# Graph attention with residual norm: double-buffered residual tile, and a reordered end-of-head evacuation and normalisation schedule

A Trainium2 kernel in raw Bass, reviewed for correctness before it was run.

## The reference

~~~python
import numpy as np
import jax
import jax.numpy as jnp
def _softmax(x, axis=-1):
    return jax.nn.softmax(x, axis=axis)
def _gelu(x):
    return jax.nn.gelu(x, approximate=True)
def _silu(x):
    return jax.nn.silu(x)
def _sigmoid(x):
    return jax.nn.sigmoid(x)
def _layernorm(x, axis=-1, eps=1e-5):
    m = jnp.mean(x, axis=axis, keepdims=True)
    v = jnp.var(x, axis=axis, keepdims=True)
    return (x - m) / jnp.sqrt(v + eps)
def _scatter_add(tgt, idx, src, axis=0):
    return tgt.at[idx].add(src)
def _segment_sum(src, seg, n):
    return jax.ops.segment_sum(src, seg, n)
kernel_name = 'mk_adj_resnorm_d1_adj_256_2992c4'
def setup_inputs(seed: int = 0):
    np.random.seed(seed)
    _w = jnp.asarray
    def _rec_inputs():
        import jax
        import jax.numpy as jnp
        _gk = jax.random.key(seed)
        x = -0.000929 + 1 * jax.random.normal(jax.random.fold_in(_gk, 1), (8192, 256), jnp.float32)
        _a = jax.random.bernoulli(jax.random.fold_in(_gk, 2), 0.000976562, (8192, 8192))
        _a = jnp.logical_or(_a, jnp.swapaxes(_a, -1, -2))
        _a = jnp.logical_or(_a, jnp.eye(8192, dtype=bool))
        adj = _a.astype(jnp.int32)
        return x, adj
    x, adj = _rec_inputs()
    def _L0_gnn_setup():
        import jax, jax.numpy as jnp
        import numpy as np
        N = 4096
        IN_F = 256
        OUT_F = 64
        HEADS = 4
        NEG_SLOPE = 0.2
        key = jax.random.key(seed)
        k1, k2, k3, k4 = jax.random.split(key, 4)
        x = jax.random.normal(k1, (N, IN_F), dtype=jnp.float32)
        W = jax.random.normal(k2, (HEADS, IN_F, OUT_F), dtype=jnp.float32) * (1.0 / np.sqrt(IN_F))
        a = jax.random.normal(k3, (HEADS, 2 * OUT_F), dtype=jnp.float32) * (1.0 / np.sqrt(2 * OUT_F))
        adj_matrix = jax.random.randint(k4, (N, N), 0, 2, dtype=jnp.int32)
        return {'x': x, 'W': W, 'a': a, 'adj_matrix': adj_matrix}
    _L0_gnn_all = _L0_gnn_setup()
    _L0_gnn_in = {k: v for k, v in _L0_gnn_all.items() if k in ('W', 'a', )}
    del _L0_gnn_all
    return {
        "x": x,
        "adj": adj,
        "L0_gnn_W": _L0_gnn_in["W"],
        "L0_gnn_a": _L0_gnn_in["a"],
    }
def reference(x, adj, L0_gnn_W, L0_gnn_a):
    import jax
    import jax.numpy as jnp
    def _L0_gnn_ref(x, W, a, adj_matrix):
        import jax, jax.numpy as jnp
        import numpy as np
        N = 4096
        IN_F = 256
        OUT_F = 64
        HEADS = 4
        NEG_SLOPE = 0.2
        heads, in_f, out_f = W.shape
        n = x.shape[0]
        xt = jnp.einsum('ni,hio->hno', x, W)
        src = jnp.einsum('hnf,hf->hn', xt, a[:, :out_f])
        dst = jnp.einsum('hnf,hf->hn', xt, a[:, out_f:])
        e = jax.nn.leaky_relu(src[:, :, None] + dst[:, None, :], NEG_SLOPE)
        mask = (adj_matrix > 0)[None, :, :]
        e = jnp.where(mask, e, -jnp.inf)
        attention = jax.nn.softmax(e, axis=2)
        h_prime = jnp.einsum('hij,hjf->hif', attention, xt)
        return h_prime.transpose(1, 0, 2).reshape(n, heads * out_f)
    x = _layernorm(x + _L0_gnn_ref(x, L0_gnn_W, L0_gnn_a, adj), axis=-1)
    return x
_drawn_inputs = setup_inputs
def setup_inputs(seed=0):
    import zlib
    import numpy as np
    out = dict(_drawn_inputs(seed))
    spreads = {}
    factors = {}
    for name, (base, spread) in spreads.items():
        noise = np.random.default_rng([zlib.crc32(name.encode()), seed]).standard_normal(out[name].shape)
        drawn = base * np.exp(spread * noise) if base else spread * noise
        out[name] = jnp.asarray(drawn.astype(out[name].dtype))
    for name, factor in factors.items():
        out[name] = (out[name] * factor).astype(out[name].dtype)
    return out
~~~

## The kernel before

This version passed the check below.

~~~python
import concourse.bass as bass
from concourse import mybir
from contextlib import ExitStack
def gat_residual_norm(nc: bass.Bass, x: bass.AP, adj: bass.AP, W: bass.AP, a: bass.AP, out: bass.AP):
    fp32 = mybir.dt.float32
    fp16 = mybir.dt.float16
    fp8 = mybir.dt.float8e5
    fp8e4 = mybir.dt.float8e4
    u32 = mybir.dt.uint32
    i32 = mybir.dt.int32
    i8 = mybir.dt.int8
    u8 = mybir.dt.uint8
    ALU = mybir.AluOpType
    ACT = mybir.ActivationFunctionType
    AX = mybir.AxisListType
    PE = [mybir.EngineType.PE]
    RMAX = bass.bass_isa.ReduceOp.max
    P = 128
    N, F = x.shape
    H, _, O = W.shape
    B = 4
    T = 8
    CW = B * P
    RW = T * P
    NG = N // CW
    NC = N // RW
    NP = NC * H
    R = N // P
    KF = F // P
    VO = O + 1
    HV = 4 * VO
    SV = B * HV
    WX = F + 2 * H
    NB = 4
    UN = 2 * NG
    HALF = NG // 2
    SLOPE = 0.2
    EPS = 1e-5
    LOW = 2.0 ** 14
    EDGE = (0x40404040, 0x04040404)
    assert N % RW == 0 and F == KF * P and H == 4 and H * O == F and NG % NB == 0
    ctx = ExitStack()
    with ctx:
        def sb(name, shape, dt):
            return ctx.enter_context(nc.sbuf_tensor(name, shape, dt))
        def sem(name):
            return ctx.enter_context(nc.semaphore(name))
        AT = sb("AT", [P, NG, B, 2, P], u32)
        raw = sb("raw", [P, 4, B, CW], i32)
        nat = sb("nat", [P, 2, CW, B], u8)
        d_all = sb("d_all", [P, R, H], fp32)
        ab = sb("ab", [P, R, H, 2], fp32)
        ident = sb("ident", [P, P], fp32)
        mx = sb("mx", [P, H], fp32)
        M = sb("M", [P, H], fp32)
        rden = sb("rden", [P, T], fp32)
        stats = sb("stats", [P, T, 6], fp32)
        mv = sb("mv", [P, T, 2], fp32)
        rstd = sb("rstd", [P, T], fp32)
        half = sb("half", [P, T], fp32)
        shift = sb("shift", [P, T], fp32)
        big = sb("big", [P, 24144], fp32)
        def words(start, n):
            return big[:, start:start + n]
        Vr = words(0, 8320).bitcast(fp16)
        sgn = words(8320, 4096).bitcast(i8).rearrange("p (n b i) -> p n b i", n=NB, b=B)
        y = words(12416, 2048).rearrange("p (t f) -> p t f", t=T)
        u = words(14464, 1040).rearrange("p (q v) -> p q v", v=VO)
        neg = words(16384, 4096).bitcast(fp8).rearrange("p (n b i) -> p n b i", n=NB, b=B)
        srow = words(20544, 2048).rearrange("p (n i) -> p n i", n=2)
        xt = words(0, R * F).rearrange("p (r h o) -> p r h o", h=H, o=O)
        Vst = [words(16384 + n * 2080, 2080).bitcast(fp16).rearrange("p (h b v) -> p h b v", h=H, b=B) for n in range(2)]
        Wx = words(20544, KF * WX).rearrange("p (k n) -> p k n", k=KF)
        aB = words(21072, H * 2 * O).rearrange("p (h n) -> p h n", h=H)
        prod = words(21584, KF * F).rearrange("p (k h o) -> p k h o", k=KF, h=H)
        sT = words(22096, H * P)[0:R, :].rearrange("r (h p) -> r h p", h=H)
        s_all, dM, tM, tN, tP, e2 = [words(22608 + n * R * H, R * H).rearrange("p (r h) -> p r h", h=H) for n in range(6)]
        e1 = dM
        late = AT[:, HALF:NG].rearrange("p g b s i -> p (g b s i)").bitcast(fp32)
        xg = [late[:, n * B * F:(n + 1) * B * F].rearrange("p (b f) -> p b f", b=B) for n in range(2)]
        xT = [late[:, (2 + n) * B * F:(3 + n) * B * F].rearrange("p (k b q) -> p k b q", k=KF, b=B) for n in range(2)]
        UW = B * H * VO
        U1 = [late[:, n * UW:(n + 1) * UW].rearrange("p (h b v) -> p h b v", b=B, h=H) for n in range(2)]
        U2 = [late[:, (2 + n) * UW:(3 + n) * UW].rearrange("p (h b v) -> p h b v", b=B, h=H) for n in range(2)]
        acc = ctx.enter_context(nc.psum_tensor("acc", [P, 6, 512], fp32))
        tp = ctx.enter_context(nc.psum_tensor("tp", [P, 2, 512], fp32))
        s_dram = nc.dram_tensor("s_rows", [H, N], fp32, kind="Internal").ap()
        v_dram = nc.dram_tensor("v_parts", [H, NG, P, SV], fp16, kind="Internal").ap()
        w_in = sem("w_in")
        a_in = sem("a_in")
        x_in = [sem("x_in0"), sem("x_in1")]
        ident_set = sem("ident_set")
        prod_done = sem("prod_done")
        wx_done = sem("wx_done")
        xTp_done = sem("xTp_done")
        xT_done = sem("xT_done")
        xt_done = sem("xt_done")
        xt_kept = sem("xt_kept")
        mx_done = sem("mx_done")
        M_done = sem("M_done")
        exp_in = sem("exp_in")
        exp_done = sem("exp_done")
        nd_done = sem("nd_done")
        scaled = sem("scaled")
        sTp_done = sem("sTp_done")
        sT_done = sem("sT_done")
        s_out = sem("s_out")
        U1_done = sem("U1_done")
        U2_done = sem("U2_done")
        hi_done = sem("hi_done")
        lo_done = sem("lo_done")
        v_out = [sem("v_out0"), sem("v_out1")]
        v_in = [sem(f"v_in{g}") for g in range(NG)]
        raw_in = [sem(f"raw_in{k}") for k in range(4)]
        conv_done = sem("conv_done")
        tp_done = sem("tp_done")
        at_done = sem("at_done")
        row_in = [sem("row_in0"), sem("row_in1")]
        cmp_done = sem("cmp_done")
        sgn_done = sem("sgn_done")
        pos_done = sem("pos_done")
        neg_done = sem("neg_done")
        sums_done = sem("sums_done")
        part_done = sem("part_done")
        low_done = sem("low_done")
        u_done = sem("u_done")
        wu_done = sem("wu_done")
        join_done = sem("join_done")
        rden_done = sem("rden_done")
        tr_done = sem("tr_done")
        added = sem("added")
        res_in = sem("res_in")
        stats_done = sem("stats_done")
        mv_done = sem("mv_done")
        pow_done = sem("pow_done")
        shift_done = sem("shift_done")
        norm_done = sem("norm_done")
        out_done = sem("out_done")
        pe_passed = sem("pe_passed")
        pool_passed = sem("pool_passed")
        dve_passed = sem("dve_passed")
        block = ctx.enter_context(nc.Block())
        adj_v = adj.rearrange("(c p t) (g w) -> c g p t w", p=P, t=B, w=CW)
        x_v = x.rearrange("(g b p) f -> g p b f", p=P, b=B)
        res_v = x.rearrange("(c t p) f -> c p t f", p=P, t=T)
        out_v = out.rearrange("(c t p) f -> c p t f", p=P, t=T)
        s_v = s_dram.rearrange("h (c w) -> h c w", w=RW)
        sgnu = sgn.bitcast(u8)
        pos = sgn.bitcast(fp8)
        natw = [nat[:, n].rearrange("p w t -> p (w t)").bitcast(fp32) for n in range(2)]
        dflat = d_all[:, :, :].rearrange("p r h -> p (r h)")
        def word(t, n):
            return t[:, n].rearrange("p b i -> p (b i)").bitcast(u32)
        def edges(g):
            return AT[:, g].rearrange("p b s i -> p (b s i)")
        def xt_of(g):
            return xt[:, bass.ds(g * B, B)].rearrange("p b h o -> p h b o")
        def e_row(e, g):
            return e[:, bass.ds(g * B, B), :].rearrange("p b h -> p h b")
        def e_of(e, g):
            return e_row(e, g).unsqueeze(3).broadcast_to([P, H, B, O])
        def V_part(n, part):
            return Vst[n].rearrange("p h b v -> p (h b) v")[:, :, part * VO:(part + 1) * VO]
        def rows_of(U):
            return U.rearrange("p h b v -> p (h b) v")
        def slot(t, cd):
            q = t * 2 + cd
            return q // 3, (q % 3) * 2 * VO
        PIECES = ((0, 6), (6, 12), (12, 15), (15, 16))
        PART_OF_ROWS = (0, 0, 0, 1, 1, 1, 2, 2)
        def acc_piece(piece, part):
            q0, q1 = PIECES[piece]
            n = min(3, q1 - q0)
            v = acc[:, q0 // 3:(q1 + 2) // 3, 0:n * 2 * VO].rearrange("p k (s n) -> p k s n", s=n)
            return v[:, :, :, part * VO:(part + 1) * VO]
        def u_piece(piece):
            q0, q1 = PIECES[piece]
            n = min(3, q1 - q0)
            return u[:, q0:q1, :].rearrange("p (k s) v -> p k s v", s=n)
        def scalar_blocks(g):
            return B - g % 2
        def made_at(first, s):
            if not first:
                return [s // 2] if s % 2 == 0 else []
            if s < NG:
                return [k - UN for k in range(NG, UN) if (k - NG) * 2 // 3 == s]
            return [k for k in range(UN) if k * 3 // 2 == s - NG]
        def kept_at(first, after_first, s):
            if first:
                return [k for z in range(max(0, s - 2), s - 1) for k in made_at(True, z)]
            if s < 3:
                return [k - UN for z in range(s + 4 * NG - (2 if after_first else 3), s + 4 * NG - (1 if after_first else 2))
                        if z < 4 * NG for k in made_at(after_first, z)]
            return made_at(False, s - 3)
        @block.sync
        def _(sp):
            for k in range(KF):
                sp.dma_start(Wx[:, k, 0:F].rearrange("p (h o) -> p h o", h=H),
                             W[:, k * P:(k + 1) * P, :].rearrange("h p o -> p h o")).then_inc(w_in, 16)
            sp.dma_start(aB, a.rearrange("(q h) n -> q h n", q=1).broadcast_to([P, H, 2 * O])).then_inc(a_in, 16)
            def load(c, u):
                sp.wait_ge(conv_done, c * UN + u + 1)
                sp.dma_start(raw[:, u % 4], adj_v[2 * c + u % 2, u // 2]).then_inc(raw_in[u % 4], 16)
            with sp.Fori(0, NG // 4) as i:
                for n in range(4):
                    sp.wait_ge(xTp_done, 4 * i + n + 1)
                    sp.dma_start(xg[n % 2], x_v[4 * i + n]).then_inc(x_in[n % 2], 16)
                    sp.wait_ge(conv_done, 4 * i + n + 1)
                    sp.dma_start(raw[:, n], adj_v[n % 2, 2 * i + n // 2]).then_inc(raw_in[n], 16)
            for k in range(NG, NG + 4):
                load(0, k)
            def load_rows(c, h):
                sp.dma_start(srow[:, h % 2, :], s_v[h, c].partition_broadcast(P)).then_inc(row_in[h % 2], 16)
            def load_V(h, g):
                sp.dma_start(Vr[:, g * SV:(g + 1) * SV], v_dram[h, g]).then_inc(v_in[g], 16)
            sp.wait_ge(s_out, 16)
            load_rows(0, 0)
            with sp.Fori(0, HALF) as i:
                for n in range(2):
                    sp.wait_ge(lo_done, 2 * i + n + 3)
                    sp.dma_start(v_dram[:, 2 * i + n].rearrange("h p v -> p h v"),
                                 Vst[n].rearrange("p h b v -> p h (b v)")).then_inc(v_out[n], 16)
            sp.wait_ge(lo_done, NG + 2)
            sp.wait_ge(U2_done, 2 * NG)
            sp.wait_ge(hi_done, 2 * NG)
            for g in range(NG):
                sp.wait_ge(v_out[g % 2], 16 * (g // 2 + 2))
                load_V(0, g)
            def chunk(c, first=False, more=2):
                for h in range(H):
                    for g in range(NG):
                        s = h * NG + g
                        z = s - 2
                        if not (first and z < 0) and not (more == 0 and h == H - 1 and g >= 2):
                            sp.wait_ge(sums_done, 4 * NG * c + z + 5)
                            load_V((z // NG + 1) % H, z % NG)
                        if g == 3 and h < H - 1:
                            load_rows(c, h + 1)
                        if g == 3 and h == H - 1 and more:
                            load_rows(c + 1, 0)
                        for k in made_at(first, s):
                            ahead = (k + 4) // UN + 1
                            if ahead <= more:
                                load(c + ahead, (k + 4) % UN)
            chunk(0, first=True)
            with sp.Fori(1, NC - 2) as c:
                chunk(c)
            chunk(NC - 2, more=1)
            chunk(NC - 1, more=0)
        @block.gpsimd
        def _(pool):
            nc.gpsimd.memset(ident[:, :], 0.0).then_inc(ident_set, 1)
            pool.wait_ge(ident_set, 1)
            nc.gpsimd.affine_select(out=ident[:, :], in_=ident[:, :], compare_op=ALU.not_equal, fill=1.0,
                                    base=0, pattern=[[-1, P]], channel_multiplier=1).then_inc(ident_set, 1)
            nc.gpsimd.memset(half[:, :], -0.5).then_inc(ident_set, 1)
            pool.wait_ge(mx_done, 1)
            nc.gpsimd.partition_all_reduce(M[:, :], mx[:, :], P, RMAX).then_inc(M_done, 1)
            with pool.Fori(0, NG // 2) as i:
                for n in range(2):
                    g = 2 * i + n
                    pool.wait_ge(scaled, 2)
                    pool.wait_ge(lo_done, g + 1)
                    nc.gpsimd.tensor_tensor(out=U2[n][:, :, :, 0:O], in0=xt_of(g), in1=e_of(e2, g),
                                            op=ALU.mult).then_inc(U2_done, 1)
                    nc.gpsimd.tensor_copy(U2[n][:, :, :, O], e_row(e2, g)).then_inc(U2_done, 1)
            def load_res(c):
                pool.dma_start(y[:, :, :], res_v[c]).then_inc(res_in, 16)
            def deviation(c):
                pool.wait_ge(mv_done, c + 1)
                pool.sem_inc(pool_passed, 1)
                nc.gpsimd.tensor_scalar(rstd[:, :], mv[:, :, 1], EPS, None, ALU.add).then_inc(pow_done, 1)
                pool.wait_ge(pow_done, 2 * c + 1)
                nc.gpsimd.tensor_tensor(out=rstd[:, :], in0=rstd[:, :], in1=half[:, :], op=ALU.pow).then_inc(pow_done, 1)
                nc.gpsimd.tensor_scalar(shift[:, :], mv[:, :, 0], -1.0, None, ALU.mult).then_inc(shift_done, 1)
                pool.wait_ge(pow_done, 2 * c + 2)
                pool.wait_ge(shift_done, 2 * c + 1)
                nc.gpsimd.tensor_tensor(out=shift[:, :], in0=shift[:, :], in1=rstd[:, :], op=ALU.mult).then_inc(shift_done, 1)
            def store(c):
                pool.wait_ge(norm_done, T * c + T)
                pool.dma_start(out_v[c], y[:, :, :]).then_inc(out_done, 16)
            pool.wait_ge(lo_done, NG + 2)
            pool.wait_ge(U2_done, 2 * NG)
            load_res(0)
            def chunk(c):
                deviation(c - 1)
                store(c - 1)
                pool.wait_ge(out_done, 16 * c)
                load_res(c)
            with pool.Fori(1, NC) as c:
                chunk(c)
            deviation(NC - 1)
            store(NC - 1)
            pool.wait_ge(out_done, 16 * NC)
        @block.scalar
        def _(act):
            with act.Fori(0, NG // 2) as i:
                for n in range(2):
                    g = 2 * i + n
                    act.wait_ge(xTp_done, g + 3)
                    act.wait_ge(xt_done, g + 1)
                    nc.scalar.activation(xT[n].rearrange("p k b q -> p (k b q)"),
                                         acc[:, 0:2, :].rearrange("p k n -> p (k n)"), ACT.Copy).then_inc(xT_done, 1)
            act.wait_ge(sTp_done, 1)
            act.wait_ge(wx_done, 2)
            nc.scalar.activation(sT.rearrange("r h p -> r (h p)"), acc[0:R, 0, 0:H * P], ACT.Copy).then_inc(sT_done, 1)
            act.wait_ge(sT_done, 1)
            act.dma_start(s_dram.rearrange("h (r p) -> r h p", p=P), sT).then_inc(s_out, 16)
            act.wait_ge(exp_in, 4)
            nc.scalar.activation(e2, dM, ACT.Exp, scale=SLOPE).then_inc(exp_done, 1)
            act.wait_ge(exp_done, 1)
            nc.scalar.activation(e1, dM, ACT.Exp).then_inc(exp_done, 1)
            nc.scalar.activation(ab[:, :, :, 0], tN, ACT.Exp).then_inc(exp_done, 1)
            nc.scalar.activation(ab[:, :, :, 1], tP, ACT.Exp).then_inc(exp_done, 1)
            act.sem_inc(v_out[0], 16)
            act.sem_inc(v_out[1], 16)
            with act.Fori(0, NG // 2) as i:
                for n in range(2):
                    g = 2 * i + n
                    act.wait_ge(U1_done, 2 * g + 2)
                    act.wait_ge(U2_done, 2 * g + 2)
                    act.wait_ge(v_out[n], 16 * i + 16)
                    nc.scalar.activation(V_part(n, 0), rows_of(U1[n]), ACT.Copy, scale=1.0 / LOW).then_inc(hi_done, 1)
                    nc.scalar.activation(V_part(n, 2), rows_of(U2[n]), ACT.Copy, scale=1.0 / LOW).then_inc(hi_done, 1)
            def sign(g, h, b):
                r = (g * B + b) * H + h
                return nc.scalar.activation(sgn[:, g % NB, b, :], srow[:, h % 2, :], ACT.Sign,
                                            bias=dflat[:, r:r + 1], scale=-1.0)
            def low(p, part):
                if part < 2:
                    act.wait_ge(part_done, 2 * p + part + 1)
                else:
                    act.wait_ge(sums_done, (p + 1) * NG + 4)
                if part == 0:
                    act.wait_ge(added, p + 1)
                for piece in ((0,), (1,), (2, 3))[part]:
                    ins = nc.scalar.activation(u_piece(piece), acc_piece(piece, 1), ACT.Copy, scale=1.0 / LOW)
                ins.then_inc(low_done, 1)
            def normalise(c, ts):
                act.wait_ge(shift_done, 2 * c + 2)
                for t in ts:
                    nc.scalar.activation(y[:, t, :], y[:, t, :], ACT.Identity, bias=shift[:, t:t + 1],
                                         scale=rstd[:, t:t + 1]).then_inc(norm_done, 1)
            def chunk(c, first=False):
                for h in range(H):
                    p = c * H + h
                    act.wait_ge(row_in[h % 2], 32 * c + 16 * (h // 2 + 1))
                    for g in range(NG):
                        act.wait_ge(sums_done, p * NG + g + 1)
                        for b in range(scalar_blocks(g)):
                            ins = sign(g, h, b)
                            if b == scalar_blocks(g) - 1:
                                ins.then_inc(sgn_done, 1)
                            if g == 2 and b > 0 and not (first and h == 0):
                                low(p - 1, b - 1)
                        if g in (12, 13, 14, 15) and h == 0 and not first:
                            normalise(c - 1, (2 * g - 24, 2 * g - 23))
            act.wait_ge(nd_done, 1)
            act.wait_ge(lo_done, NG + 2)
            act.wait_ge(U2_done, 2 * NG)
            chunk(0, first=True)
            with act.Fori(1, NC) as c:
                chunk(c)
            for part in range(3):
                low(NP - 1, part)
            normalise(NC - 1, range(T))
        @block.vector
        def _(dve):
            dve.sem_inc(xTp_done, 2)
            dve.sem_inc(xt_done, 2)
            dve.sem_inc(conv_done, 4)
            dve.sem_inc(sums_done, 4)
            dve.sem_inc(neg_done, 4)
            dve.sem_inc(u_done, 3)
            dve.sem_inc(added, 1)
            dve.sem_inc(lo_done, 2)
            dve.sem_inc(xt_kept, 1)
            dve.sem_inc(at_done, 2)
            dve.sem_inc(tp_done, 2)
            dve.sem_inc(xT_done, 1)
            dve.wait_ge(w_in, 16 * KF)
            dve.wait_ge(a_in, 16)
            wv = Wx[:, :, 0:F].rearrange("p k (h o) -> p k h o", h=H)
            for n in range(2):
                for k in range(KF):
                    if n and k == 0:
                        dve.wait_ge(wx_done, 1)
                    nc.vector.tensor_tensor(out=prod[:, k], in0=wv[:, k], in1=aB[:, :, n * O:(n + 1) * O],
                                            op=ALU.mult).then_inc(prod_done, 1)
                dve.wait_ge(prod_done, KF * (n + 1))
                nc.vector.tensor_reduce(Wx[:, :, F + n * H:F + (n + 1) * H], prod, AX.X, ALU.add).then_inc(wx_done, 1)
            def leave(g):
                dve.wait_ge(xt_done, g + 3)
                nc.vector.tensor_copy(xt[:, bass.ds(g * B, B)].rearrange("p b h o -> p b (h o)"), acc[:, 2:2 + B, 0:F])
                nc.vector.tensor_copy(s_all[:, bass.ds(g * B, B), :], acc[:, 2:2 + B, F:F + H])
                nc.vector.tensor_copy(d_all[:, bass.ds(g * B, B), :], acc[:, 2:2 + B, F + H:WX]).then_inc(xt_kept, 1)
            def convert(k, u, plane):
                dve.wait_ge(raw_in[u % 4], 16 * (k // 4) + 16 if isinstance(k, int) else 4 * (k - u % 4) + 16)
                dve.wait_ge(tp_done, k + 1)
                dve.sem_inc(dve_passed, 1)
                to = nat[:, u % 2].rearrange("p (z w) t -> p z t w", z=2)
                of = raw[:, u % 4].rearrange("p t (z w) -> p z t w", z=2)
                if plane == 0:
                    nc.vector.tensor_scalar(to.bitcast(fp8e4), of, 0.0, 1.0, ALU.is_gt, ALU.add, saturate=False).then_inc(conv_done, 1)
                else:
                    nc.vector.tensor_scalar(to, of, 0.0, 59.0, ALU.is_gt, ALU.add).then_inc(conv_done, 1)
            def keep(k, u, plane, fresh=False, n=0, g=0):
                dve.wait_ge(tp_done, k + 3)
                if not fresh:
                    z = (g - u // 2) % NG
                    dve.wait_ge(pos_done if z == 0 else neg_done, n + 1 if z == 0 else n - z + 5)
                to = AT[:, u // 2, :, u % 2, :]
                of = tp[:, u % 2, :].bitcast(u32).rearrange("p (b i) -> p b i", b=B)
                if fresh:
                    nc.vector.tensor_scalar(to, of, EDGE[0], None, ALU.bitwise_and).then_inc(at_done, 1)
                else:
                    nc.vector.scalar_tensor_tensor(out=to, in0=to, scalar=EDGE[1 - plane], in1=of,
                                                   op0=ALU.bitwise_and, op1=ALU.bitwise_or).then_inc(at_done, 1)
            for g in range(NG):
                convert(g, g, 0)
                leave(g)
                if g:
                    keep(g - 1, g - 1, 0, fresh=True)
            dve.wait_ge(xt_kept, NG + 1)
            nc.vector.tensor_reduce(mx[:, :], d_all[:, :, :].rearrange("p r h -> p h r"), AX.X, ALU.max).then_inc(mx_done, 1)
            keep(NG - 1, NG - 1, 0, fresh=True)
            dve.wait_ge(M_done, 1)
            Mb = M[:, :].unsqueeze(1).broadcast_to([P, R, H])
            nc.vector.tensor_tensor(out=dM, in0=d_all[:, :, :], in1=Mb, op=ALU.subtract).then_inc(exp_in, 1)
            nc.vector.tensor_tensor(out=tM, in0=s_all, in1=Mb, op=ALU.add).then_inc(exp_in, 1)
            dve.wait_ge(exp_in, 2)
            nc.vector.tensor_scalar(dflat, dflat, -1.0, None, ALU.mult).then_inc(nd_done, 1)
            nc.vector.tensor_scalar(tN, tM, 1.0 - SLOPE, 0.0, ALU.mult, ALU.min).then_inc(exp_in, 1)
            nc.vector.tensor_scalar(tP, tM, SLOPE - 1.0, 0.0, ALU.mult, ALU.min).then_inc(exp_in, 1)
            dve.wait_ge(exp_done, 4)
            nc.vector.tensor_scalar(e1, e1, LOW, None, ALU.mult).then_inc(scaled, 1)
            nc.vector.tensor_scalar(e2, e2, LOW, None, ALU.mult).then_inc(scaled, 1)
            dve.wait_ge(scaled, 2)
            def table1(g, n):
                nc.vector.tensor_tensor(out=U1[n][:, :, :, 0:O], in0=xt_of(g), in1=e_of(e1, g), op=ALU.mult).then_inc(U1_done, 1)
                nc.vector.tensor_copy(U1[n][:, :, :, O], e_row(e1, g)).then_inc(U1_done, 1)
            def lows(g, n):
                dve.wait_ge(hi_done, 2 * g + 2)
                nc.vector.scalar_tensor_tensor(out=V_part(n, 1), in0=V_part(n, 0), scalar=-LOW, in1=rows_of(U1[n]),
                                               op0=ALU.mult, op1=ALU.add)
                nc.vector.scalar_tensor_tensor(out=V_part(n, 3), in0=V_part(n, 2), scalar=-LOW, in1=rows_of(U2[n]),
                                               op0=ALU.mult, op1=ALU.add).then_inc(lo_done, 1)
            table1(0, 0)
            with dve.Fori(0, HALF - 1) as i:
                table1(2 * i + 1, 1)
                lows(2 * i, 0)
                dve.wait_ge(lo_done, 2 * i + 3)
                table1(2 * i + 2, 0)
                lows(2 * i + 1, 1)
                dve.wait_ge(lo_done, 2 * i + 4)
            table1(NG - 1, 1)
            lows(NG - 2, 0)
            lows(NG - 1, 1)
            dve.wait_ge(lo_done, NG + 2)
            for n in range(2):
                dve.wait_ge(v_out[n], 16 * (HALF + 1))
            def compares(n, g, h):
                dve.wait_ge(sums_done, n + 1)
                for b in range(scalar_blocks(g), B):
                    r = (g * B + b) * H + h
                    ins = nc.vector.tensor_scalar(sgnu[:, g % NB, b, :], srow[:, h % 2, :], dflat[:, r:r + 1], 255.0,
                                                  ALU.is_gt, ALU.mult)
                ins.then_inc(cmp_done, 1)
            def masks_of(n, g, plane, cmps, kept):
                dve.wait_ge(at_done, kept)
                dve.wait_ge(cmp_done, cmps)
                dve.wait_ge(sgn_done, n + 1)
                nc.vector.scalar_tensor_tensor(out=word(sgn, g % NB), in0=word(sgn, g % NB), scalar=EDGE[plane], in1=edges(g),
                                               op0=ALU.bitwise_and, op1=ALU.bitwise_and).then_inc(pos_done, 1)
            def rest_of(n, g, plane, kept):
                dve.wait_ge(at_done, kept)
                dve.wait_ge(sums_done, n + 1)
                dve.wait_ge(pos_done, n + 1)
                nc.vector.scalar_tensor_tensor(out=word(neg, g % NB), in0=edges(g), scalar=EDGE[plane], in1=word(sgn, g % NB),
                                               op0=ALU.bitwise_and, op1=ALU.bitwise_xor).then_inc(neg_done, 1)
            def high(p, part):
                dve.wait_ge(low_done, 3 * p + part + 1)
                for piece in ((0,), (1,), (2, 3))[part]:
                    ins = nc.vector.tensor_tensor(out=u_piece(piece), in0=u_piece(piece), in1=acc_piece(piece, 0), op=ALU.add)
                ins.then_inc(u_done, 1)
            def weigh(p, ec, eh):
                dve.wait_ge(u_done, 3 * p + 6)
                w = ab[:, bass.ds(ec * T, T), eh, :]
                u4 = u.rearrange("p (t c) v -> p t c v", c=2)
                nc.vector.tensor_tensor(out=u4, in0=u4, in1=w.unsqueeze(3).broadcast_to([P, T, 2, VO]),
                                        op=ALU.mult).then_inc(wu_done, 1)
            def join(p):
                dve.wait_ge(wu_done, p + 1)
                u4 = u.rearrange("p (t c) v -> p t c v", c=2)
                nc.vector.tensor_tensor(out=u4[:, :, 0], in0=u4[:, :, 0], in1=u4[:, :, 1], op=ALU.add).then_inc(join_done, 1)
            def inverse(p):
                dve.wait_ge(join_done, p + 1)
                nc.vector.reciprocal(rden[:, :], u.rearrange("p (t c) v -> p t c v", c=2)[:, :, 0, O]).then_inc(rden_done, 1)
            def divide(p):
                dve.wait_ge(rden_done, p + 1)
                u4 = u.rearrange("p (t c) v -> p t c v", c=2)
                nc.vector.tensor_tensor(out=u4[:, :, 1, 0:O], in0=u4[:, :, 0, 0:O],
                                        in1=rden[:, :].unsqueeze(2).broadcast_to([P, T, O]), op=ALU.mult).then_inc(tr_done, 1)
            def add_on(p, ec, eh):
                dve.wait_ge(res_in, 16 * ec + 16)
                dve.wait_ge(tr_done, p + 1)
                u4 = u.rearrange("p (t c) v -> p t c v", c=2)
                yh = y[:, :, eh * O:(eh + 1) * O]
                nc.vector.tensor_tensor(out=yh, in0=yh, in1=u4[:, :, 1, 0:O], op=ALU.add).then_inc(added, 1)
            def moments(c, ts):
                dve.wait_ge(added, 4 * c + 5)
                for t in ts:
                    nc.vector.bn_stats(stats[:, t, :], y[:, t, :]).then_inc(stats_done, 1)
            def spread(c):
                dve.wait_ge(stats_done, T * c + T)
                dve.sem_inc(dve_passed, 1)
                for t in range(T):
                    ins = nc.vector.bn_aggr(mv[:, t, :], stats[:, t, :])
                ins.then_inc(mv_done, 1)
            def chunk(c, plane, first=False, after_first=False, more=True):
                last = [UN * c + 2 * g + 4 for g in range(NG)]
                for h in range(H):
                    dve.wait_ge(row_in[h % 2], 32 * c + 16 * (h // 2 + 1))
                    for g in range(NG):
                        s = h * NG + g
                        n = c * H * NG + s
                        p = c * H + h - 1
                        ec, eh = (c - 1, H - 1) if h == 0 else (c, h - 1)
                        ended = not (first and h == 0)
                        masks_of(n, g, plane, c * H * HALF + h * HALF + (g + 1) // 2, last[g])
                        if g < NG - 1:
                            if scalar_blocks(g + 1) < B:
                                compares(n + 1, g + 1, h)
                        for k in kept_at(first, after_first, s):
                            if k < 0:
                                keep(UN * (c + 1) + k, k + UN, plane, first, n, g)
                                last[(k + UN) // 2] = UN * (c + 1) + k + 3
                            elif more:
                                keep(UN * (c + 1) + k, k, 1 - plane, False, n, g)
                                last[k // 2] = UN * (c + 1) + k + 3
                        if g == 2:
                            rest_of(n, g, plane, last[g])
                        for k in made_at(first, s):
                            if k < 0:
                                convert(UN * (c + 1) + k, k + UN, plane)
                            elif more:
                                convert(UN * (c + 1) + k, k, 1 - plane)
                        if g != 2:
                            rest_of(n, g, plane, last[g])
                        if ended:
                            if g == 2:
                                for part in range(3):
                                    high(p, part)
                            if g == 3:
                                weigh(p, ec, eh)
                            if g == 4:
                                join(p)
                            if g == 5:
                                inverse(p)
                            if g == 6:
                                divide(p)
                            if g == 7:
                                add_on(p, ec, eh)
                        if h == 0 and not first:
                            if g == 8:
                                moments(c - 1, range(0, 4))
                            if g == 9:
                                moments(c - 1, range(4, T))
                            if g == 10:
                                spread(c - 1)
            chunk(0, 0, first=True)
            chunk(1, 1, after_first=True)
            with dve.Fori(1, NC // 2 - 1) as i:
                chunk(2 * i, 0)
                chunk(2 * i + 1, 1)
            chunk(NC - 2, 0)
            chunk(NC - 1, 1, more=False)
            for part in range(3):
                high(NP - 1, part)
            weigh(NP - 1, NC - 1, H - 1)
            join(NP - 1)
            inverse(NP - 1)
            divide(NP - 1)
            add_on(NP - 1, NC - 1, H - 1)
            moments(NC - 1, range(T))
            spread(NC - 1)
        @block.tensor
        def _(pe):
            pe.wait_ge(ident_set, 3)
            def turn_x(g, n, i):
                pe.wait_ge(x_in[n], 16 * i + 16)
                pe.wait_ge(xT_done, g + 1)
                for k in range(KF):
                    for b in range(B):
                        ins = nc.tensor.transpose(acc[:, k, b * P:(b + 1) * P], xg[n][:, b, k * P:(k + 1) * P], ident[:, :])
                ins.then_inc(xTp_done, 1)
            def project(g, n):
                pe.wait_ge(xT_done, g + 2)
                pe.wait_ge(xt_kept, g + 1)
                for b in range(B):
                    for k in range(KF):
                        ins = nc.tensor.matmul(acc[:, 2 + b, 0:WX], xT[n][:, k, b, :], Wx[:, k, :],
                                               start=(k == 0), stop=(k == KF - 1))
                ins.then_inc(xt_done, 1)
            def turn_masks(k, u):
                pe.wait_ge(conv_done, k + 5)
                pe.wait_ge(at_done, k + 1)
                for b in range(B):
                    ins = nc.tensor.transpose(tp[:, u % 2, b * P:(b + 1) * P], natw[u % 2][:, b * P:(b + 1) * P], ident[:, :])
                ins.then_inc(tp_done, 1)
            turn_x(0, 0, 0)
            pe.wait_ge(wx_done, 2)
            with pe.Fori(0, NG // 2 - 1) as i:
                turn_x(2 * i + 1, 1, i)
                project(2 * i, 0)
                turn_masks(2 * i, 0)
                turn_x(2 * i + 2, 0, i + 1)
                project(2 * i + 1, 1)
                turn_masks(2 * i + 1, 1)
            turn_x(NG - 1, 1, NG // 2 - 1)
            project(NG - 2, 0)
            turn_masks(NG - 2, 0)
            project(NG - 1, 1)
            turn_masks(NG - 1, 1)
            pe.wait_ge(xt_kept, NG + 1)
            for h in range(H):
                ins = nc.tensor.transpose(acc[0:R, 0, h * P:(h + 1) * P], s_all[:, :, h], ident[:, :])
            ins.then_inc(sTp_done, 1)
            pe.wait_ge(sT_done, 1)
            def sums(p, g):
                pe.wait_ge(neg_done, p * NG + g + 5)
                pe.wait_ge(v_in[g], 16 * p + 16)
                pe.sem_inc(pe_passed, 1)
                opened = set()
                def add(b, cd, t):
                    m = (pos, neg)[cd]
                    k, o = slot(t, cd)
                    opens = g == 0 and k not in opened
                    opened.add(k)
                    v = g * SV + b * HV + cd * 2 * VO
                    return nc.tensor.matmul(acc[:, k, o:o + 2 * VO], m[:, g % NB, b, t * P:(t + 1) * P], Vr[:, v:v + 2 * VO],
                                            start=opens, stop=False, skip_group_check=True)
                if g in (0, NG - 1):
                    for t in range(T):
                        if g == 0 and t in (0, 3, 6):
                            pe.wait_ge(u_done, 3 * p + PART_OF_ROWS[t] + 1)
                            pe.sem_inc(pe_passed, 1)
                        for b in range(B):
                            for cd in range(2):
                                ins = add(b, cd, t)
                        if g == NG - 1 and t in (2, 5):
                            ins.then_inc(part_done, 1)
                else:
                    for b in range(B):
                        for cd in range(2):
                            for t in range(T):
                                ins = add(b, cd, t)
                ins.then_inc(sums_done, 1)
            def one_pass(p, units):
                for g in range(NG):
                    for k, u in units(g):
                        turn_masks(k, u)
                    sums(p, g)
            for h in range(H):
                one_pass(h, lambda g, h=h: [(UN + k, k % UN) for k in made_at(True, h * NG + g)])
            with nc.Fori(H, NP - H, engines=PE, hint_back_edge=True) as p:
                one_pass(p, lambda g: [((p + H) * HALF + g // 2, g // 2)] if g % 2 == 0 else [])
            with nc.Fori(NP - H, NP, engines=PE, hint_back_edge=True) as p:
                one_pass(p, lambda g: [])
_INS = ['x', 'adj', 'L0_gnn_W', 'L0_gnn_a']
_OUTS = [((8192, 256), 'float32')]
def kernel(**inputs):
    import numpy as _np
    import concourse.bacc as _bacc
    from concourse import mybir as _mybir
    from concourse.bass_utils import run_bass_kernel_spmd as _run
    nc = _bacc.Bacc("TRN2", target_bir_lowering=False, num_devices=1)
    arrays, args = {}, []
    for name in _INS:
        a = _np.ascontiguousarray(inputs[name])
        arrays[f"in_{name}_dram"] = a
        args.append(nc.dram_tensor(f"in_{name}_dram", a.shape, _mybir.dt.from_np(a.dtype), kind="ExternalInput").ap())
    for i, (shape, dtype) in enumerate(_OUTS):
        dt = _mybir.dt.from_np(_np.dtype(dtype))
        args.append(nc.dram_tensor(f"out_{i}_dram", shape, dt, kind="ExternalOutput").ap())
    gat_residual_norm(nc, *args)
    r = _run(nc, [arrays], core_ids=[0])
    return r.results[0]["out_0_dram"]
~~~

## The change

The residual and output tile `y` becomes two buffers, each with its own load semaphore. The rows of a later chunk can then be loaded while an earlier chunk is normalised and stored. The normalise steps on ScalarE are spread one per group over the second head of the next chunk. The PSUM sums of a finished head leave one group earlier, so TensorE can reopen its banks sooner, and the weigh, join, divide and add steps each move up a group.

~~~diff
--- before.py
+++ after.py
@@ -58,14 +58,14 @@
         mv = sb("mv", [P, T, 2], fp32)
         rstd = sb("rstd", [P, T], fp32)
         half = sb("half", [P, T], fp32)
         shift = sb("shift", [P, T], fp32)
-        big = sb("big", [P, 24144], fp32)
+        big = sb("big", [P, 26192], fp32)
         def words(start, n):
             return big[:, start:start + n]
         Vr = words(0, 8320).bitcast(fp16)
         sgn = words(8320, 4096).bitcast(i8).rearrange("p (n b i) -> p n b i", n=NB, b=B)
-        y = words(12416, 2048).rearrange("p (t f) -> p t f", t=T)
+        y = [words(start, 2048).rearrange("p (t f) -> p t f", t=T) for start in (12416, 24144)]
         u = words(14464, 1040).rearrange("p (q v) -> p q v", v=VO)
         neg = words(16384, 4096).bitcast(fp8).rearrange("p (n b i) -> p n b i", n=NB, b=B)
         srow = words(20544, 2048).rearrange("p (n i) -> p n i", n=2)
         xt = words(0, R * F).rearrange("p (r h o) -> p r h o", h=H, o=O)
@@ -128,9 +128,9 @@
         join_done = sem("join_done")
         rden_done = sem("rden_done")
         tr_done = sem("tr_done")
         added = sem("added")
-        res_in = sem("res_in")
+        res_in = [sem("res_in0"), sem("res_in1")]
         stats_done = sem("stats_done")
         mv_done = sem("mv_done")
         pow_done = sem("pow_done")
         shift_done = sem("shift_done")
@@ -263,10 +263,10 @@
                     pool.wait_ge(lo_done, g + 1)
                     nc.gpsimd.tensor_tensor(out=U2[n][:, :, :, 0:O], in0=xt_of(g), in1=e_of(e2, g),
                                             op=ALU.mult).then_inc(U2_done, 1)
                     nc.gpsimd.tensor_copy(U2[n][:, :, :, O], e_row(e2, g)).then_inc(U2_done, 1)
-            def load_res(c):
-                pool.dma_start(y[:, :, :], res_v[c]).then_inc(res_in, 16)
+            def load_res(c, n):
+                pool.dma_start(y[n], res_v[c]).then_inc(res_in[n], 16)
             def deviation(c):
                 pool.wait_ge(mv_done, c + 1)
                 pool.sem_inc(pool_passed, 1)
                 nc.gpsimd.tensor_scalar(rstd[:, :], mv[:, :, 1], EPS, None, ALU.add).then_inc(pow_done, 1)
@@ -275,23 +275,26 @@
                 nc.gpsimd.tensor_scalar(shift[:, :], mv[:, :, 0], -1.0, None, ALU.mult).then_inc(shift_done, 1)
                 pool.wait_ge(pow_done, 2 * c + 2)
                 pool.wait_ge(shift_done, 2 * c + 1)
                 nc.gpsimd.tensor_tensor(out=shift[:, :], in0=shift[:, :], in1=rstd[:, :], op=ALU.mult).then_inc(shift_done, 1)
-            def store(c):
+            def store(c, n):
                 pool.wait_ge(norm_done, T * c + T)
-                pool.dma_start(out_v[c], y[:, :, :]).then_inc(out_done, 16)
+                pool.dma_start(out_v[c], y[n]).then_inc(out_done, 16)
             pool.wait_ge(lo_done, NG + 2)
             pool.wait_ge(U2_done, 2 * NG)
-            load_res(0)
-            def chunk(c):
-                deviation(c - 1)
-                store(c - 1)
-                pool.wait_ge(out_done, 16 * c)
-                load_res(c)
-            with pool.Fori(1, NC) as c:
-                chunk(c)
-            deviation(NC - 1)
-            store(NC - 1)
+            load_res(0, 0)
+            load_res(1, 1)
+            def chunk(c, n):
+                deviation(c)
+                store(c, n)
+                pool.wait_ge(out_done, 16 * c + 16)
+                load_res(c + 2, n)
+            with pool.Fori(0, NC // 2 - 1) as i:
+                chunk(2 * i, 0)
+                chunk(2 * i + 1, 1)
+            for c in (NC - 2, NC - 1):
+                deviation(c)
+                store(c, c % 2)
             pool.wait_ge(out_done, 16 * NC)
         @block.scalar
         def _(act):
             with act.Fori(0, NG // 2) as i:
@@ -335,14 +338,14 @@
                     act.wait_ge(added, p + 1)
                 for piece in ((0,), (1,), (2, 3))[part]:
                     ins = nc.scalar.activation(u_piece(piece), acc_piece(piece, 1), ACT.Copy, scale=1.0 / LOW)
                 ins.then_inc(low_done, 1)
-            def normalise(c, ts):
+            def normalise(c, n, ts):
                 act.wait_ge(shift_done, 2 * c + 2)
                 for t in ts:
-                    nc.scalar.activation(y[:, t, :], y[:, t, :], ACT.Identity, bias=shift[:, t:t + 1],
+                    nc.scalar.activation(y[n][:, t, :], y[n][:, t, :], ACT.Identity, bias=shift[:, t:t + 1],
                                          scale=rstd[:, t:t + 1]).then_inc(norm_done, 1)
-            def chunk(c, first=False):
+            def chunk(c, n, first=False):
                 for h in range(H):
                     p = c * H + h
                     act.wait_ge(row_in[h % 2], 32 * c + 16 * (h // 2 + 1))
                     for g in range(NG):
@@ -350,21 +353,23 @@
                         for b in range(scalar_blocks(g)):
                             ins = sign(g, h, b)
                             if b == scalar_blocks(g) - 1:
                                 ins.then_inc(sgn_done, 1)
-                            if g == 2 and b > 0 and not (first and h == 0):
-                                low(p - 1, b - 1)
-                        if g in (12, 13, 14, 15) and h == 0 and not first:
-                            normalise(c - 1, (2 * g - 24, 2 * g - 23))
+                            if g == 2 and b < 3 and not (first and h == 0):
+                                low(p - 1, b)
+                        if h == 1 and g >= 8 and not first:
+                            normalise(c - 1, 1 - n, (g - 8,))
             act.wait_ge(nd_done, 1)
             act.wait_ge(lo_done, NG + 2)
             act.wait_ge(U2_done, 2 * NG)
-            chunk(0, first=True)
-            with act.Fori(1, NC) as c:
-                chunk(c)
+            chunk(0, 0, first=True)
+            with act.Fori(0, NC // 2 - 1) as i:
+                chunk(2 * i + 1, 1)
+                chunk(2 * i + 2, 0)
+            chunk(NC - 1, 1)
             for part in range(3):
                 low(NP - 1, part)
-            normalise(NC - 1, range(T))
+            normalise(NC - 1, (NC - 1) % 2, range(T))
         @block.vector
         def _(dve):
             dve.sem_inc(xTp_done, 2)
             dve.sem_inc(xt_done, 2)
@@ -500,18 +505,18 @@
                 dve.wait_ge(rden_done, p + 1)
                 u4 = u.rearrange("p (t c) v -> p t c v", c=2)
                 nc.vector.tensor_tensor(out=u4[:, :, 1, 0:O], in0=u4[:, :, 0, 0:O],
                                         in1=rden[:, :].unsqueeze(2).broadcast_to([P, T, O]), op=ALU.mult).then_inc(tr_done, 1)
-            def add_on(p, ec, eh):
-                dve.wait_ge(res_in, 16 * ec + 16)
+            def add_on(p, ec, eh, n):
+                dve.wait_ge(res_in[n], 8 * (ec - n) + 16)
                 dve.wait_ge(tr_done, p + 1)
                 u4 = u.rearrange("p (t c) v -> p t c v", c=2)
-                yh = y[:, :, eh * O:(eh + 1) * O]
+                yh = y[n][:, :, eh * O:(eh + 1) * O]
                 nc.vector.tensor_tensor(out=yh, in0=yh, in1=u4[:, :, 1, 0:O], op=ALU.add).then_inc(added, 1)
-            def moments(c, ts):
+            def moments(c, n, ts):
                 dve.wait_ge(added, 4 * c + 5)
                 for t in ts:
-                    nc.vector.bn_stats(stats[:, t, :], y[:, t, :]).then_inc(stats_done, 1)
+                    nc.vector.bn_stats(stats[:, t, :], y[n][:, t, :]).then_inc(stats_done, 1)
             def spread(c):
                 dve.wait_ge(stats_done, T * c + T)
                 dve.sem_inc(dve_passed, 1)
                 for t in range(T):
@@ -527,8 +532,10 @@
                         p = c * H + h - 1
                         ec, eh = (c - 1, H - 1) if h == 0 else (c, h - 1)
                         ended = not (first and h == 0)
                         masks_of(n, g, plane, c * H * HALF + h * HALF + (g + 1) // 2, last[g])
+                        if ended and g == 1:
+                            high(p, 0)
                         if g < NG - 1:
                             if scalar_blocks(g + 1) < B:
                                 compares(n + 1, g + 1, h)
                         for k in kept_at(first, after_first, s):
@@ -537,36 +544,33 @@
                                 last[(k + UN) // 2] = UN * (c + 1) + k + 3
                             elif more:
                                 keep(UN * (c + 1) + k, k, 1 - plane, False, n, g)
                                 last[k // 2] = UN * (c + 1) + k + 3
-                        if g == 2:
-                            rest_of(n, g, plane, last[g])
                         for k in made_at(first, s):
                             if k < 0:
                                 convert(UN * (c + 1) + k, k + UN, plane)
                             elif more:
                                 convert(UN * (c + 1) + k, k, 1 - plane)
-                        if g != 2:
-                            rest_of(n, g, plane, last[g])
+                        rest_of(n, g, plane, last[g])
                         if ended:
+                            if g == 1:
+                                high(p, 1)
+                                high(p, 2)
                             if g == 2:
-                                for part in range(3):
-                                    high(p, part)
+                                weigh(p, ec, eh)
                             if g == 3:
-                                weigh(p, ec, eh)
+                                join(p)
                             if g == 4:
-                                join(p)
+                                inverse(p)
                             if g == 5:
-                                inverse(p)
+                                divide(p)
                             if g == 6:
-                                divide(p)
-                            if g == 7:
-                                add_on(p, ec, eh)
+                                add_on(p, ec, eh, 1 - plane if h == 0 else plane)
                         if h == 0 and not first:
                             if g == 8:
-                                moments(c - 1, range(0, 4))
+                                moments(c - 1, 1 - plane, range(0, 4))
                             if g == 9:
-                                moments(c - 1, range(4, T))
+                                moments(c - 1, 1 - plane, range(4, T))
                             if g == 10:
                                 spread(c - 1)
             chunk(0, 0, first=True)
             chunk(1, 1, after_first=True)
@@ -580,10 +584,10 @@
             weigh(NP - 1, NC - 1, H - 1)
             join(NP - 1)
             inverse(NP - 1)
             divide(NP - 1)
-            add_on(NP - 1, NC - 1, H - 1)
-            moments(NC - 1, range(T))
+            add_on(NP - 1, NC - 1, H - 1, 1)
+            moments(NC - 1, 1, range(T))
             spread(NC - 1)
         @block.tensor
         def _(pe):
             pe.wait_ge(ident_set, 3)
~~~

## The check

The check is the build for the chip, then a run in the instruction-level simulator with its race detector on. The run must end, and the outputs must be finite and agree with the reference within bounds. The ways it can end:

A. it passes
B. a data race: two accesses to the same memory (SBUF, PSUM or DRAM) that nothing orders, a PSUM bank conflict among them
C. a semaphore race: a wait that different increments can meet, or an increment or clear that is not ordered with a wait and can change what the wait sees
D. deadlock or hang: instructions wait on each other for ever, whether the build finds the cycle, the simulator stops, or the run times out
E. NaN or inf turns up in an output or on the way
F. wrong values: finite, but they differ from the reference by more than the check allows
G. a read of memory that was never written or still holds another tile's data, or an access out of bounds
H. the build refuses the kernel: no space, an operand or instruction that the hardware rules do not allow, or a check of the builder such as low-precision accumulation
I. the chip stops the program with an error

## The review, before the run

Constants: NG=16, NC=8, H=4, T=8, UN=32. Slot (p, g) is group g of pass p.

**Space.** `big` grows to 26192 words, 104768 B per partition. `AT` takes 65536, `raw` 32768, `nat` 4096, and the small tensors about 4032. The total is about 211200 B. The Trainium skill, "SBUF — State Buffer", gives roughly 208 KiB usable (212992 B), so about 1.8 KB is left. It fits, but it is the tightest number here. The six tables from 22608 end at 22608+1536=24144, where `y[1]` starts, so `y[1]` aliases nothing. `y[0]` keeps its old place over `xt`, behind the same `lo_done` and `U2_done` waits.

**`res_in` counts.** `add_on` waits for `8 * (ec - n) + 16`. With ec=n+2k this is 16k+16, the (k+1)th load of that buffer. Pool loads 0 and 1, then c+2 for c=0..5, which is four loads per buffer. The last wait, ec=7 and n=1, is 64=4·16. Parity holds: at h=0, ec=c-1 takes `1 - plane`; otherwise it takes `plane`.

**`y[n]` reuse.** `load_res(c + 2, n)` follows `pool.wait_ge(out_done, 16 * c + 16)`, so store c has landed. That store waited for `norm_done` T·c+T. The last two stores share `out_done` without a wait between them, but the only later wait is the full 128.

**`mv`, the place of least trust.** The old order ran through the residual load: load c came after deviation(c-1). Now load c follows only store c-2, so that edge no longer orders `spread(c)` writing `mv` after Pool's reads in deviation(c-1). Another path does. ScalarE's `normalise(c - 1, ...)` in chunk c, h=1, waits for `shift_done` 2c. Pool's last increment there comes after both of its `mv` reads, through its `pow_done` and `shift_done` waits. The following signs raise `sgn_done`, which `masks_of` awaits on VectorE. `spread(c)` runs only in chunk c+1, g=10, or in the tail for the last chunk, so it is ordered. The same path covers `stats`.

**`rstd`, `shift`.** deviation(c) still follows store(c-1) in Pool's stream, and that store waits for every normalise of c-1.

**Deadlock around the earlier `high`.** VectorE at (p,1) now blocks on `low_done`, raised by ScalarE at (p,2).
- ScalarE gets there with `sums_done` ≥ 16p+3. With the initial 4, this means pass p-1 through g=14.
- `low(p-1, 0)` and `low(p-1, 1)` need `part_done` from sums(p-1,15). `low(p-1, 2)` needs `sums_done` 16p+4, the end of that same group.
- `added` ≥ p needs add_on(p-2), issued at (p-1,6).
- sums(p-1,15) needs masks already issued, and V loaded after sums(p-2,15).
- The `keep` between the `high` calls needs transposes from (p-1,14), or (p-1,15) in the first chunk. Both precede sums(p,0), where TensorE waits for `u_done`.
- `convert` in the first chunk needs the transpose of unit k-2, from an earlier slot or the setup.

No cycle is found.

**PSUM banks.** Parts cover banks 0–1, 2–3 and 4–5. `high` follows `low` of the same part, and TensorE reopens each part after its `u_done`. Rows 0–2, 3–5 and 6–7 match those banks.

**`u`.** `weigh` waits for 3p+6, which is the initial 3 plus all parts. Each later step waits for the one before it, and `low` rewrites `u` only after `added`.

**Masks.** Moving `rest_of` at g=2 after `convert` is harmless. `keep` preserves the current plane's bits, and `rest_of` still waits for the updated `last[g]`.

**ScalarE loop.** Chunks are 0, then 1..6 in pairs with n=c%2, then 7. `normalise` covers t=0..7 once per chunk, so `norm_done` reaches 64. The `shift_done` wait in chunk c, h=1 depends on spread(c-1) in chunk c, h=0, which is earlier, so it cannot stall for ever.

**Build.** One extra semaphore is added. Every old `y[:, t, :]` use is converted to `y[n]`. Expressions such as `2 * i + 1` were already used on other engines.

**Numerics.** The arithmetic is unchanged.

Chances: A 90%, B 3%, C 1%, D 2%, E 0.5%, F 1%, G 0.5%, H 1.5%, I 0.5%.
Forecast: A

## The result

The version passed the check. It also gave the right result on a Trainium2 chip.

## An earlier try

An earlier version of this change failed with a semaphore race:

~~~text
SemaphoreRace: DVE (I-3883) waits for semaphore $164 res_in >= 16, which can be met by Pool (I-1339) (incremented it to 16) and also by Pool (I-1340) (incremented it to 32): on hardware the wait may pass after either.
~~~

From that version to this one:

~~~diff
--- before.py
+++ after.py
@@ -129,7 +129,7 @@
         rden_done = sem("rden_done")
         tr_done = sem("tr_done")
         added = sem("added")
-        res_in = sem("res_in")
+        res_in = [sem("res_in0"), sem("res_in1")]
         stats_done = sem("stats_done")
         mv_done = sem("mv_done")
         pow_done = sem("pow_done")
@@ -265,7 +265,7 @@
                                             op=ALU.mult).then_inc(U2_done, 1)
                     nc.gpsimd.tensor_copy(U2[n][:, :, :, O], e_row(e2, g)).then_inc(U2_done, 1)
             def load_res(c, n):
-                pool.dma_start(y[n], res_v[c]).then_inc(res_in, 16)
+                pool.dma_start(y[n], res_v[c]).then_inc(res_in[n], 16)
             def deviation(c):
                 pool.wait_ge(mv_done, c + 1)
                 pool.sem_inc(pool_passed, 1)
@@ -507,7 +507,7 @@
                 nc.vector.tensor_tensor(out=u4[:, :, 1, 0:O], in0=u4[:, :, 0, 0:O],
                                         in1=rden[:, :].unsqueeze(2).broadcast_to([P, T, O]), op=ALU.mult).then_inc(tr_done, 1)
             def add_on(p, ec, eh, n):
-                dve.wait_ge(res_in, 16 * ec + 16)
+                dve.wait_ge(res_in[n], 8 * (ec - n) + 16)
                 dve.wait_ge(tr_done, p + 1)
                 u4 = u.rearrange("p (t c) v -> p t c v", c=2)
                 yh = y[n][:, :, eh * O:(eh + 1) * O]
~~~

## Why

**The two residual loads in flight.** Pool issues `load_res(0, 0)` and `load_res(1, 1)` with no wait between them. In the earlier try both raised one `res_in`, and the tool refused it: the wait for 16 "can be met by Pool (I-1339) (incremented it to 16) and also by Pool (I-1340) (incremented it to 32)". The count was right, but it did not say which load had landed.

The version that passes uses `.then_inc(res_in[n], 16)` and `dve.wait_ge(res_in[n], 8 * (ec - n) + 16)`. The diff between the two versions touches only those lines and the declaration. For buffer 0, chunks 0, 2, 4 and 6 wait for 16, 32, 48 and 64; for buffer 1, chunks 1, 3, 5 and 7 do the same.

Within one buffer, load c+2 is issued only after `pool.wait_ge(out_done, 16 * c + 16)`. That store followed all normalise steps of chunk c, and so all its `add_on` steps. No second increment of the same semaphore can therefore meet an earlier wait.

The Trainium skill, "DMA: Bandwidth & Descriptors", gives the same rule: one semaphore for each slot in flight, because engine completions of two transfers mix in a shared count.

**Reuse of `y`.** `add_on` for chunk c writes `y[n]` from h=1, g=6, while `normalise(c - 1, 1 - n, (g - 8,))` still works at h=1, g=8 to 15. The buffers differ by parity. With one `y` and this schedule, VectorE would stop in `add_on` at (h=1, g=6), before it issues the masks of g=7. ScalarE's later normalise at g=11 needs the sums of g=7, so the store and the next load would never come (not run).

**`mv`, `rstd` and `shift`.** Load c no longer follows `deviation(c-1)`, so `spread` needs another order. It has one: Pool's last `shift_done` increment follows both reads of `mv`. In chunk c, h=1, ScalarE's `normalise(c - 1, ...)` waits for `shift_done` 2c, the last increment of `deviation(c-1)`; the signs after it raise `sgn_done`, which `masks_of` awaits. `spread(c)` comes later, in chunk c+1 at g=10, or in the tail for the last chunk. `rstd` and `shift` are rewritten for chunk c+1 only after `pool.wait_ge(norm_done, T * c + T)`.

**The earlier evacuation.** `high` stands in VectorE's stream at g=1; ScalarE's `low` stands at g=2 of the same head. ScalarE gets there on `sums_done` 16q+3 for head q, which with the initial 4 means sums through (q-1, 14). `low` then needs the sums of (q-1, 15), whose masks VectorE issued one head earlier. Its `added` wait is met by an `add_on` at (q-1, 6). Nothing that `low` needs stands behind `high` on VectorE. Had `low` moved to g=4, ScalarE would first need the sums of (q, 0), for which TensorE waits on the `u_done` that `high` raises, and all three would wait for ever (not run).

**Space.** `y[1]` begins at word 24144, where the last setup table ends. The build accepted the larger `big`.

The earlier try decides only the `res_in` point. The other orders are read from the code; the pass agrees with them but does not single out which edge carries each one. Whether the change is faster is not shown.

## On a chip

This version gave the right result on a Trainium2 chip, which the result states. By the skill page on DMA, completions of two transfers sharing a semaphore can mix on trn2, and stale data were seen there; the separate semaphores in the code remove that for the two residual loads. How the result varies over repeated runs or other inputs is not shown.

## The review in hindsight

The forecast was right. The deciding step was to follow each edge that the second buffer removed and look for its replacement: "that edge no longer orders `spread(c)` writing `mv`", followed by the path through `shift_done` and `sgn_done`. The trace of the earlier `high` with real counts closed the deadlock question in the same way.

One gap is real. Under `res_in` the review checks totals and parity: "the (k+1)th load of that buffer". Totals alone would also have fitted the earlier try, whose wait for `16 * ec + 16` had matching counts and still failed. What makes the wait unambiguous is that the next load on the same semaphore cannot start until that wait has passed. The review holds the needed line, under `y[n]` reuse, and there asks which stores share `out_done`, but does not join it to `res_in`.

It called `mv` the place of least trust and gave a semaphore race 1%. The earlier try shows that the load semaphore was a delicate spot in this change too.

## What to carry to other kernels

When a buffer is doubled so that two DMA loads can be in flight, give each slot its own completion semaphore; a shared count can be right in total and still be met by the wrong load, as the earlier try shows. Check that the next load on one semaphore cannot start before the earlier loads on it are known to have landed or the last wait on it has passed, or that the wait takes the full count of the loads in flight. Then list the orders that the old single buffer gave for free, and find for each a remaining chain of waits.
